# A change to a kernel

A Trainium2 kernel in Tile for eight cores. Each change is traced through the code before it is run; then its result is given, and at the end why.

## The inputs

From the reference program:

~~~python
kernel_name = 'mk_metaformer_d1_conv_nchw384_r2_16ce35'
~~~

The reference program's inputs, by name, type and shape, before any split over the cores:

~~~text
x: bfloat16 [16, 192, 32, 32]
L0_conv_temperature: bfloat16 [8, 1, 1]
L0_conv_qkv_w: bfloat16 [576, 192]
L0_conv_qkv_b: bfloat16 [576]
L0_conv_proj_w: bfloat16 [192, 192]
L0_conv_proj_b: bfloat16 [192]
L0_ffn_gate_w: bfloat16 [192, 4]
L0_ffn_gate_b: bfloat16 [4]
L0_ffn_w1: bfloat16 [4, 192, 768]
L0_ffn_b1: bfloat16 [4, 768]
L0_ffn_w2: bfloat16 [4, 768, 192]
L0_ffn_b2: bfloat16 [4, 192]
~~~

## The kernel

This version passes the check below. Parts that the changes do not touch are left out, as marked.

~~~python
import math
from concourse import bass, mybir
from concourse.masks import make_identity
BF = mybir.dt.bfloat16
F32 = mybir.dt.float32
I32 = mybir.dt.int32
ACT = mybir.ActivationFunctionType
OP = mybir.AluOpType
AX = mybir.AxisListType
ET = mybir.EngineType
def input_shard_spec():
    return {"x": (("core_a", "core_b", "hbm"), None, None, None)}
def kernel(tc, ins, outs):
    nc = tc.nc
    out = outs[0]
    x = ins["x"]
    p = "L0_conv_"
    f = "L0_ffn_"
    PE, DVE, SC, POOL, SP = nc.tensor, nc.vector, nc.scalar, nc.gpsimd, nc.sync
    with (
        tc.sbuf_pool(name="const", bufs=1) as cp,
        tc.sbuf_pool(name="work", bufs=2) as wk,
        tc.sbuf_pool(name="small", bufs=4) as sm,
        tc.sbuf_pool(name="probs", bufs=6) as pp,
        tc.psum_pool(name="ps_s", bufs=3) as ps_s,
        tc.psum_pool(name="ps_o", bufs=1) as ps_o,
        tc.psum_pool(name="ps_m", bufs=1) as ps_m,
        tc.manual_schedule(engines={ET.PE, ET.Activation, ET.DVE, ET.Pool}),
    ):
        SC.preload_act_table(ACT.Abs_reciprocal_sqrt)
        xs = [cp.tile([96, 2, 1024], BF, name=f"x{b}") for b in range(2)]
        xv = [x[b].rearrange("(t p) h w -> p t (h w)", p=96) for b in range(2)]
        wq = cp.tile([96, 6, 192], BF, name="wq")
# ... lines 34 to 38 left out
        braw = cp.tile([128, 2], BF, name="braw")
        DVE.memset(braw[:], 0.0)
        traw = cp.tile([128, 1], BF, name="traw")
# ... lines 42 to 48 left out
        temp1 = cp.tile([128, 8], BF, name="temp1")
# ... lines 50 to 53 left out
        qkvb = cp.tile([128, 384], BF, name="qkvb")
        SP.dma_start(out=qkvb[:], in_=ins[p + "qkv_b"][0:384].unsqueeze(0).broadcast_to([128, 384]))
        SP.dma_start(out=xs[1][:], in_=xv[1])
        wp = cp.tile([96, 2, 192], BF, name="wp")
        SP.dma_start(out=wp[:], in_=ins[p + "proj_w"].rearrange("(t p) c -> p t c", p=96))
        ident = cp.tile([128, 128], BF, name="ident")
        wTp = cp.tile([96, 2, 2, 4, 32], BF, name="wTp")
        blk = cp.tile([128, 128], BF, name="blk")
        ones = cp.tile([96, 96], BF, name="ones")
        eps6 = cp.tile([96, 1], F32, name="eps6")
# ... lines 64 to 66 left out
        DVE.memset(wTp[:], 0.0)
        POOL.memset(blk[:], 0.0)
        for h in range(4):
            POOL.memset(blk[32 * h : 32 * h + 24, 32 * h : 32 * h + 32], 1.0)
        id24 = ident[:].rearrange("p (h d) -> p h d", d=32)[:, :, 24:25]
        POOL.tensor_copy(blk[:].rearrange("p (h d) -> p h d", d=32)[:, :, 24:25], id24)
        state = {"due": 0, "set": [], "more": 0, "bank": "m", "sent": -1}
        def mis(shape, dt, name):
            if state["bank"] == "s":
                return ps_s.tile(shape, dt, name=name, tag="s")
            return ps_m.tile(shape, dt, name=name, tag="m")
        def rsqrt(dst, src, shape, tag):
            y0 = sm.tile(shape, F32, name="y0", tag=tag + "y0", bufs=1)
            a = sm.tile(shape, F32, name="ra", tag=tag + "ra", bufs=1)
            y1 = sm.tile(shape, F32, name="y1", tag=tag + "y1", bufs=1)
            def guess():
                DVE.tensor_scalar(y0[:].bitcast(I32), src.bitcast(I32), -0.5, float(0x5F3759DF), OP.mult, OP.add)
            def it(cur, nxt):
                DVE.scalar_tensor_tensor(a[:], cur, -0.5, cur, OP.mult, OP.mult)
                DVE.tensor_tensor(a[:], a[:], src, OP.mult)
                DVE.scalar_tensor_tensor(nxt, a[:], 1.5, cur, OP.add, OP.mult)
            return [lambda: (guess(), it(y0[:], y1[:])), lambda: it(y1[:], dst)]
        warm = cp.tile([128, 512], BF, name="warm")
        DVE.memset(warm[:], 0.0)
        wps = ps_o.tile([128, 512], F32, name="wps", tag="o")
        for i in range(8):
            PE.matmul(wps[:], warm[:, 0:128], warm[:], start=i == 0, stop=i == 7)
        def busy(n):
            for _ in range(n):
                PE.matmul(wps[:], warm[:, 0:128], warm[:], start=True, stop=True)
        wsum = sm.tile([96, 6], F32, name="wsum", bufs=1)
        wmean = sm.tile([96, 6], F32, name="wmean", bufs=1)
        wc = cp.tile([96, 6, 192], BF, name="wc")
        wT = cp.tile([96, 2, 576], BF, name="wT")
        def centre(ts, t0, n):
            DVE.tensor_reduce(wsum[:, t0 : t0 + n], wq[:, t0 : t0 + n, :], AX.X, OP.add)
            DVE.tensor_scalar(wmean[:, t0 : t0 + n], wsum[:, t0 : t0 + n], 1.0 / 192, None, OP.mult)
            for t in ts:
                DVE.tensor_scalar(wc[:, t, :], wq[:, t, :], wmean[:, t : t + 1], None, OP.subtract)
        centre((0, 2), 0, 4)
        psA = ps_m.tile([96, 2, 2, 96], BF, name="psA", tag="m")
# ... lines 108 to 110 left out
        xsq = cp.tile([96, 2, 1024], BF, name="xsq0", tag="hT1")
        xn = cp.tile([96, 2, 1024], BF, name="xn", tag="hT0")
# ... lines 113 to 119 left out
        for hf in range(2):
            sl = slice(hf * 512, hf * 512 + 512)
            s = ps_s.tile([96, 2, 512], F32, name="lnps", tag="s")
# ... lines 123 to 127 left out
        m2 = [wk.tile([96, 512], F32, name="m2", tag="uqb") for _ in range(2)]
        var = [wk.tile([96, 512], F32, name="var", tag="urn") for _ in range(2)]
        rstd0 = [wk.tile([96, 512], BF, name="rstd0", tag="osb") for _ in range(2)]
        m24 = cp.tile([128, 1], F32, name="m24")
        DVE.tensor_reduce(m24[:], id24, AX.XY, OP.add)
        tv = cp.tile([128, 1], F32, name="tv")
        DVE.tensor_copy(tv[:], traw[:])
        bv2 = cp.tile([128, 2], F32, name="bv2")
        DVE.tensor_copy(bv2[:], braw[:])
        na = cp.tile([128, 1], F32, name="na")
        DVE.scalar_tensor_tensor(na[:], tv[:], -1.0, tv[:], OP.mult, OP.min)
        tm = cp.tile([128, 1], F32, name="tm")
        DVE.tensor_scalar(tm[:], tv[:], -1.0, 1.0, OP.mult, OP.add)
        bqo = cp.tile([128, 1], F32, name="bqo")
        bsq = cp.tile([128, 2], F32, name="bsq")
        tq = cp.tile([128, 1], F32, name="tq")
# ... lines 144 to 146 left out
        tempf = cp.tile([128, 8], F32, name="tempf")
        DVE.tensor_copy(tempf[:], temp1[:])
        tabs = cp.tile([128, 8], F32, name="tabs")
        DVE.scalar_tensor_tensor(tabs[:], tempf[:], -1.0, tempf[:], OP.mult, OP.max)
        tneg = cp.tile([128, 8], F32, name="tneg")
        DVE.tensor_scalar(tneg[:], tabs[:], -1.0, None, OP.mult)
        tflag = cp.tile([1, 2], F32, name="tflag")
        DVE.tensor_reduce(tflag[:, 0:1], tabs[0:1, :], AX.X, OP.max)
        tflagi = cp.tile([1, 1], I32, name="tflagi")
# ... lines 156 to 163 left out
        m24n = cp.tile([128, 1], F32, name="m24n")
# ... lines 165 to 179 left out
        qkT = [cp.tile([128, 4, 1024], BF, name=f"qkT{b}") for b in range(2)]
        def unit_a(w, hf):
            sl = slice(hf * 512, hf * 512 + 512)
            s = ps_s.tile([128, 2, 512], F32, name="un", tag="s")
# ... lines 184 to 191 left out
            sq = wk.tile([128, 512], BF, name="usq", tag="usq")
            SC.activation(sq[:], s[:, 0, :], ACT.Square, bias=bsq[:, w : w + 1])
            qb = wk.tile([128, 512], F32, name="uqb", tag="uqb")
# ... lines 195 to 199 left out
        def unit_b(w, hf, u):
            s, sq, qb = u
            sl = slice(hf * 512, hf * 512 + 512)
            PE.matmul(s[:, 1, :], blk[:], sq[:], start=True, stop=True)
            rn = wk.tile([128, 512], F32, name="urn", tag="urn")
            SC.activation(rn[:], s[:, 1, :], ACT.Abs_reciprocal_sqrt)
            DVE.scalar_tensor_tensor(qkT[0][:, 2 * w, sl], rn[:], 1e12, qb[:], OP.min, OP.mult)
        def wt_prep(ts, dst):
            ps = ps_m.tile([96, 2, 2, 96], BF, name="wps", tag="m")
            for cc in range(2):
                for i, t in enumerate(ts):
                    PE.transpose(ps[:, cc, i, :], wc[:, t, cc * 96 : (cc + 1) * 96], ident[0:96, 0:96])
            for cc in range(2):
                DVE.tensor_copy(dst(cc), ps[:, cc, :, :])
# ... lines 214 to 229 left out
        va = [cp.tile([128, 8, 8, 32], BF, name=f"va{b}") for b in range(2)]
        for b in range(2):
            POOL.memset(va[b][:, :, :, 24:32], 0.0)
            POOL.memset(va[b][:, :, :, 24:25], 1.0)
        qkn = cp.tile([128, 8, 4, 4, 32], BF, name="qkn")
        POOL.memset(qkn[:, :, :, :, 24:32], 0.0)
        POOL.memset(qkn[:, :, 2:4, :, 24:25], 1.0)
        sel4 = cp.tile([128, 4], BF, name="sel4")
        POOL.tensor_copy(sel4[:].unsqueeze(2), id24)
        gwa = cp.tile([128, 4], BF, name="gwa")
        gwb = cp.tile([128, 4], BF, name="gwb")
        gwr = cp.tile([128, 4], BF, name="gwr")
        POOL.memset(gwb[:], 0.0)
        SP.dma_start(out=gwa[:], in_=ins[f + "gate_w"][0:128, :])
        SP.dma_start(out=gwb[0:63, :], in_=ins[f + "gate_w"][128:191, :])
        SP.dma_start(out=gwr[:], in_=ins[f + "gate_w"][191:192, :].broadcast_to([128, 4]))
        w1x = cp.tile([128, 3, 4, 3, 128], BF, name="w1x")
        wrow = cp.tile([128, 4, 768], BF, name="wrow", tag="every0")
# ... lines 248 to 250 left out
        for e in range(4):
            for u in range(2):
                for i in range(3):
                    r = (64, 0)[i] if u == 1 and i < 2 else 64 * i
                    n = 63 if i == 2 else 64
                    SP.dma_start(
                        out=w1x[64 * u : 64 * u + n, i, e, :, :],
# ... lines 258 to 261 left out
        pb = cp.tile([128, 192], BF, name="pb")
        POOL.memset(pb[:], 0.0)
        SP.dma_start(out=pb[24:25, :], in_=ins[p + "proj_b"][:].unsqueeze(0))
        bv = cp.tile([128, 2, 128], BF, name="bv")
        POOL.memset(bv[:], 0.0)
        for g in range(2):
            for h in range(4):
                o = 384 + g * 96 + h * 24
                SP.dma_start(
                    out=bv[32 * h : 32 * h + 24, g, 24:25], in_=ins[p + "qkv_b"][o : o + 24].unsqueeze(1)
                )
        w2 = cp.tile([128, 4, 6, 192], BF, name="w2")
        for e in range(4):
            SP.dma_start(out=w2[:, e, :, :], in_=ins[f + "w2"][e].rearrange("(k p) c -> p k c", p=128))
        b2b = cp.tile([16, 4, 192], BF, name="b2b")
        POOL.memset(b2b[:], 0.0)
        for t in range(4):
            SP.dma_start(out=b2b[4 * t : 4 * t + 4, t, :], in_=ins[f + "b2"][:, :])
        aT = [cp.tile([128, 2, 512], BF, name=f"aT{k}") for k in range(2)]
        yt = cp.tile([128, 4, 384], BF, name="yt")
        POOL.memset(yt[:, :, 319:320], 1.0)
        POOL.memset(yt[:, :, 383:384], 1.0)
        yT = [cp.tile([128, 3, 512], BF, name="yT0")]
        x1 = [cp.tile([128, 4, 192], F32, name=f"x1_{k}", tag=f"x1_{k % 3}") for k in range(4)]
        hT = {}
        gat = [cp.tile([128, 4, 4], F32, name=f"gat{k}") for k in range(4)]
        pw = cp.tile([128, 2, 192], BF, name="pw")
        gws = {}
        def prep_wt(ts, g):
            def go():
                for t in ts:
                    if t % 2:
                        DVE.tensor_scalar(wc[:, t, :], wq[:, t, :], wmean[:, t : t + 1], None, OP.subtract)
                ps = mis([96, 2, 2, 96], BF, "wps")
                for cc in range(2):
                    for i, t in enumerate(ts):
                        PE.transpose(ps[:, cc, i, :], wc[:, t, cc * 96 : (cc + 1) * 96], ident[0:96, 0:96])
                for cc in range(2):
                    dst = wT[:, cc, 0:384].rearrange("p (w g o) -> p w g o", w=2, g=2)[:, :, g, :]
                    DVE.tensor_copy(dst, ps[:, cc, :, :])
            return go
        def prep_offsets():
            for t in range(8):
                POOL.tensor_copy(qkn[:, t, 0:2, :, 24], tneg[:].rearrange("p (g h) -> p g h", g=2))
        def prep_proj():
            wpp = cp.tile([96, 2, 8, 32], BF, name="wpp")
            POOL.memset(wpp[:], 0.0)
            DVE.tensor_copy(wpp[:, :, :, 0:24], wp[:].rearrange("p t (h d) -> p t h d", d=24))
            ps = mis([128, 2, 192], BF, "wps")
# ... lines 311 to 316 left out
                    )
            DVE.tensor_copy(pw[:], ps[:])
        def prep_bias():
            ps = mis([128, 192], F32, "wps")
            for g in range(2):
                PE.matmul(ps[:], bv[:, g, :], pw[:, g, :], start=g == 0, stop=g == 1)
            t = sm.tile([128, 192], F32, name="pbt", bufs=1)
            DVE.tensor_tensor(t[:], ps[:], pb[:], OP.add)
            DVE.tensor_tensor(pw[:, 0, :], pw[:, 0, :], t[:], OP.add)
        def prep_w1(e, u, i, eng):
            wr = wrow[:, e, :].rearrange("p (j u q) -> p u j q", u=2, q=128)
            sl = slice(64 * u, 64 * u + (63 if i == 2 else 64))
            eng.tensor_tensor(w1x[sl, i, e, :, :], w1x[sl, i, e, :, :], wr[sl, u, :, :], OP.subtract)
        def prep_gates():
            ga = sm.tile([128, 4], F32, name="ga", bufs=1)
            DVE.tensor_tensor(ga[:], gwa[:], gwr[:], OP.subtract)
            hi = cp.tile([128, 4], BF, name="gahi")
            DVE.tensor_copy(hi[:], ga[:])
            lo = cp.tile([128, 4], BF, name="galo")
            DVE.tensor_tensor(lo[:], ga[:], hi[:], OP.subtract)
            gb = sm.tile([64, 4], F32, name="gb", bufs=1)
            DVE.tensor_tensor(gb[:], gwb[0:64, :], gwr[0:64, :], OP.subtract)
            bb = cp.tile([128, 4], BF, name="gbb")
            DVE.memset(bb[:], 0.0)
            DVE.tensor_copy(bb[0:64, :], gb[:])
            gl = cp.tile([64, 4], BF, name="gblo")
# ... lines 343 to 345 left out
            zr = cp.tile([1, 4], BF, name="gbz")
# ... lines 347 to 349 left out
        class Qk:
            def __init__(self, b):
                self.b = b
                self.qk = cp.tile([128, 8, 4, 96], BF, name=f"qk{b}", tag="qk")
                self.n2 = cp.tile([128, 4, 8, 4], F32, name=f"n2{b}", tag="n2")
                self.rn = cp.tile([128, 4, 8, 4], F32, name=f"rn{b}", tag="rn")
                self.rstd = cp.tile([128, 8], F32, name=f"rstd{b}", tag="rstd")
                self.red = []
            def square(self):
                self.x2 = cp.tile([96, 2, 1024], BF, name=f"xsq{self.b}", tag="hT1")
                for h in range(2):
                    sl = slice(h * 512, (h + 1) * 512)
                    POOL.tensor_tensor(self.x2[:, :, sl], xs[1][:, :, sl], xs[1][:, :, sl], OP.mult)
            def stats(self):
                ps = mis([128, 8, 4], F32, "stps")
                for t in range(8):
                    sl = slice(t * 128, (t + 1) * 128)
                    for cc in range(2):
                        PE.matmul(ps[:, t, 0:2], xs[1][:, cc, sl], ones[:, 0:2], start=cc == 0, stop=cc == 1)
                    for cc in range(2):
                        PE.matmul(ps[:, t, 2:4], self.x2[:, cc, sl], ones[:, 0:2], start=cc == 0, stop=cc == 1)
                self.st = sm.tile([128, 8, 4], F32, name="stsb", bufs=1)
                DVE.tensor_copy(self.st[:], ps[:])
            def stats_items(self):
                v2 = sm.tile([128, 8], F32, name="v2")
                def go():
                    mu = sm.tile([128, 8], F32, name="mu", bufs=1)
                    DVE.tensor_scalar(mu[:], self.st[:, :, 0], 1.0 / 192, None, OP.mult)
                    mu2 = sm.tile([128, 8], F32, name="mu2", bufs=1)
                    DVE.tensor_tensor(mu2[:], mu[:], mu[:], OP.mult)
                    vr = sm.tile([128, 8], F32, name="vr", bufs=1)
                    DVE.scalar_tensor_tensor(vr[:], self.st[:, :, 2], 1.0 / 192, mu2[:], OP.mult, OP.subtract)
                    DVE.tensor_scalar(v2[:], vr[:], 0.0, 1e-6, OP.max, OP.add)
                return [go] + rsqrt(self.rstd[:], v2[:], [128, 8], "st")
            def part(self, ts, runs, gs):
# ... lines 385 to 401 left out
                for j, t in enumerate(ts):
# ... lines 403 to 409 left out
                    sqt = wk.tile([128, n, 96], BF, name="sqt", tag="sqt", bufs=4)
                    DVE.tensor_tensor(sqt[:], dst, dst, OP.mult)
                    self.red.append((t, gs, sqt))
            def reduce(self, left=0):
                while len(self.red) > left:
                    t, gs, sqt = self.red.pop(0)
                    DVE.tensor_reduce(
                        self.n2[:, gs, t, :], sqt[:].rearrange("p g (h d) -> p g h d", d=24), AX.X, OP.add
                    )
            def norm_items(self, gs):
                n = len(range(4)[gs])
                nn = sm.tile([128, n, 8, 4], F32, name="nn", tag=f"nn{n}", bufs=1)
                rs = self.rs = sm.tile([128, n, 8, 4], F32, name="rs", tag=f"rs{n}", bufs=1)
                def floor():
                    self.reduce()
                    DVE.tensor_scalar(nn[:], self.n2[:, gs, :, :], 1e-24, None, OP.max)
                def fin():
                    for i, g in enumerate(range(4)[gs]):
                        if g < 2:
                            tb = tempf[:, 4 * g : 4 * g + 4].unsqueeze(1).broadcast_to([128, 8, 4])
                            DVE.tensor_tensor(rs[:, i, :, :], rs[:, i, :, :], tb, OP.mult)
                return [floor] + rsqrt(rs[:], nn[:], [128, n, 8, 4], f"nr{n}") + [fin]
            def scale(self, t, gs, eng):
                for i, g in enumerate(range(4)[gs]):
                    eng.tensor_tensor(
                        qkn[:, t, g, :, 0:24],
                        self.qk[:, t, g, :].rearrange("p (h d) -> p h d", d=24),
                        self.rs[:, i, t, :].unsqueeze(2).broadcast_to([128, 4, 24]),
                        OP.mult,
                    )
            def trans(self, j, gs):
                n = len(range(4)[gs])
                ps = mis([128, n, 512], BF, "tps")
                for i, g in enumerate(range(4)[gs]):
                    for t in range(4):
                        PE.transpose(
                            ps[:, i, t * 128 : (t + 1) * 128],
                            qkn[:, j * 4 + t, g, :, :].rearrange("p h d -> p (h d)"),
                            ident[:],
                        )
                DVE.tensor_copy(qkT[self.b][:, gs, j * 512 : (j + 1) * 512], ps[:])
            def v(self, ts):
# ... lines 452 to 462 left out
                for j, t in enumerate(ts):
                    i = ps[:, j, :].rearrange("p (h d) -> p h d", d=24)
                    DVE.tensor_scalar(va[1][:, t, :, 0:24], i, self.rstd[:, t : t + 1], None, OP.mult)
            def job(self, runs, gs, trs, per):
                n = len(range(4)[gs])
                its = []
                for t in range(0, 8, per):
                    def go(ts=tuple(range(t, t + per))):
                        self.part(ts, runs, gs)
                        self.reduce(2)
                    its.append((96 * n * per, -9, go, 1.35))
                for fn, us in zip(self.norm_items(gs), (1.1, 0.9, 0.7, 0.2)):
                    its.append((0, -2, fn, us))
                for j in range(2):
                    for t in (j * 4 + 1, j * 4, j * 4 + 3, j * 4 + 2):
                        us = 0.2 if t % 2 else 0.17 * n
                        its.append((0, -2, lambda t=t: self.scale(t, gs, POOL if t % 2 else DVE), us))
                    tr = []
                    for i, tr_ in enumerate(trs):
                        gap = 0.3 * n if i == 0 else -2
                        tr.append((512 * len(range(4)[tr_]), gap, lambda j=j, tr_=tr_: self.trans(j, tr_), 0.6))
                    if j == 1:
                        tr.append((0, -9, lambda: setattr(self, "done", True), 0.0))
                    its.append((0, -9, lambda tr=tr: (end.update(tr=end["part"]), qs["tr"].extend(tr)), 0.0))
                return its
        mx = cp.tile([128, 8, 8], F32, name="mx")
        mxb = cp.tile([128, 8, 8], BF, name="mxb")
        def fallback(b, gs, nts):
            with tc.If(flag != 0):
                for g in gs:
                    for hh in range(4):
                        h = 4 * g + hh
                        r = slice(32 * hh, 32 * hh + 24)
                        for nt in nts:
                            ps = ps_s.tile([128, 2, 512], F32, name="mps", tag="s")
                            for m in range(2):
                                PE.matmul(
                                    ps[:, m, :],
                                    qkT[b][r, g, nt * 128 : (nt + 1) * 128],
                                    qkT[b][r, 2 + g, m * 512 : (m + 1) * 512],
                                    start=True,
                                    stop=True,
                                )
                            DVE.tensor_reduce(mx[:, h, nt : nt + 1], ps[:], AX.XY, OP.max)
                            DVE.tensor_scalar(mxb[:, h, nt : nt + 1], mx[:, h, nt : nt + 1], -1.0, None, OP.mult)
                for g in gs:
                    for nt in nts:
                        sl = slice(nt * 128, (nt + 1) * 128)
                        em = wk.tile([128, 4, 32], BF, name="emx", tag="usq")
                        DVE.memset(em[:], 0.0)
                        DVE.tensor_copy(em[:, :, 24], mxb[:, 4 * g : 4 * g + 4, nt])
                        ps = ps_s.tile([128, 128], F32, name="eps", tag="s")
                        PE.matmul(ps[:], em[:].rearrange("p h d -> p (h d)"), ident[:], start=True, stop=True)
                        DVE.scalar_tensor_tensor(
                            qkT[b][:, g, sl], qkT[b][:, g, sl], m24n[:, 0:1], ps[:], OP.mult, OP.add
                        )
        back, pend, now_seq = [], [], [0]
        qs = {key: [] for key in ("v0", "prep", "tr", "proj", "norm", "gate", "stat", "part", "v", "ffn2")}
        end = {key: 0.0 for key in qs}
        fs = {"T": 0.0, "D": 0.0, "cols": 0, "tol": 0.2}
        KEEP = (800, 800)
        def dve(us):
            us *= 1.0 if now_seq[0] < 3 else 0.9
            fs["D"] = max(fs["D"], fs["T"]) + us
            return fs["D"]
        def head(key):
            lst = qs[key]
            return lst[0] if lst and end[key] + lst[0][1] <= fs["T"] + fs["tol"] else None
        def run(key):
            c, gap, fn, us = qs[key].pop(0)
            if us:
                end[key] = dve(us)
            fn()
        def free_items(ahead=1.0):
            for key in qs:
                while head(key) and head(key)[0] == 0 and (fs["D"] - fs["T"] < ahead or head(key)[3] == 0):
                    run(key)
        def pick(keys=None):
            for key in keys or qs:
                it = head(key)
                if it and it[0] and (key != "ffn2" or fs["D"] - fs["T"] < 2.2):
                    fs["cols"] += it[0]
                    run(key)
                    return True
            return False
        def slot(two=False, base=0.9, least=1.9, keys=None):
            fs["cols"] = 0
            if back:
                back.pop(0)()
            pick(keys)
            if two:
                state["bank"] = "s"
                pick()
                state["bank"] = "m"
            free_items(1.6 if now_seq[0] < 3 else 3.2)
            fs["T"] += max(least, base + fs["cols"] / 1700)
        def keep(dst):
            while fs["cols"] < KEEP[now_seq[0] < 4]:
                n = min(512, KEEP[now_seq[0] < 4] - fs["cols"])
                PE.matmul(dst[:, 0:n], warm[:, 0:128], warm[:, 0:n], start=True, stop=True, skip_group_check=True)
                fs["cols"] += n
        def burn(n):
            ps = ps_s.tile([128, 512], F32, name="dps", tag="s")
            for _ in range(n):
                PE.matmul(ps[:], warm[:, 0:128], warm[:], start=True, stop=True, skip_group_check=True)
        banks_all = ["m", "s", "s", "s"]
        def wide(n=1, keys=None):
            for _ in range(n):
                banks_all.append(banks_all.pop(0))
                state["bank"] = banks_all[-1]
                fs["cols"] = 0
                if now_seq[0] > 3:
                    fs["tol"] = 0.1
                    free_items(2.0)
                if not pick(keys):
                    fs["T"] += 0.3
                state["bank"] = "m"
                if now_seq[0] < 4:
                    free_items(2.0)
                else:
                    fs["tol"] = 0.7
                fs["T"] += fs["cols"] / 1700
        def left(keys):
            return [it for key in keys for it in qs[key] if it[0]]
        def finish(keys):
            while any(qs[key] for key in keys):
                wide(1, keys)
        def pv(st, mt, pts):
            blk, b, g, o, done = st
            if mt == 0:
                o = st[3] = ps_o.tile([128, 512], F32, name="o", tag="o")
            n = blk[2] * 128
            w = 4 // blk[2]
            for u in range(w):
                for h in range(4):
                    PE.matmul(
                        o[32 * h : 32 * h + 32, 0:n],
                        va[b][:, mt + u, g * 4 + h, :],
                        pts[h // 2][:, h % 2, u * n : u * n + n],
                        start=mt + u == 0,
                        stop=mt + u == 7,
                        skip_group_check=True,
                    )
            if mt + w == 8:
                osb = wk.tile([128, 512], BF, name="osb", tag="osb")
                DVE.tensor_copy(osb[:, 0:n], o[:, 0:n])
                done(osb)
        def flush(n=1):
            while pend and n:
                pv(*pend.pop(0))
                n -= 1
        def quad(b, blk, g, mt, st):
            s_, t0, nt = blk
            q0 = (s_ % 2) * 512 + t0 * 128
            n = nt * 128
            tiles = [ps_s.tile([128, 2, 512], F32, name="s", tag="s") for _ in range(2)]
            keep(tiles[0][:, 0, :])
            for u in range(4 // nt):
                for j in range(2):
                    for hp in (1, 0):
                        r = slice(32 * (2 * hp + j), 32 * (2 * hp + j) + 25)
                        PE.matmul(
                            tiles[hp][:, j, u * n : u * n + n],
                            qkT[b][r, 2 + g, (mt + u) * 128 : (mt + u + 1) * 128],
                            qkT[b][r, g, q0 : q0 + n],
                            start=True,
                            stop=True,
                            skip_group_check=True,
                        )
            pts = []
            for hp in range(2):
                pt = pp.tile([128, 2, 512], BF, name="pt", tag="pt")
                SC.activation(pt[:], tiles[hp][:], ACT.Exp)
                pts.append(pt)
            two = now_seq[0] >= 4 and (len(left(("norm", "proj", "gate"))) > 1 or len(left(("ffn2",))) > 5)
            if now_seq[0] >= 8:
                two = two or len(left(("norm", "proj", "gate", "ffn2"))) > 8 - 4 * (now_seq[0] - 8) - mt // 2
            if state["due"]:
                two = len(left(state["set"])) + state["more"] > state["due"]
                state["due"] -= 1
            if len(pend) >= 2:
                flush()
            pend.append((st, mt, pts))
            slot(two)
            if mt == 0 and len(pend) == 2 and now_seq[0] >= 3:
                flush()
        def norm_items(blk, g, osb):
# ... lines 650 to 652 left out
            def den():
                ps = mis([128, 4 * nt], F32, "dnps")
                for nt_ in range(nt):
                    PE.matmul(
                        ps[:, nt_ * 4 : nt_ * 4 + 4],
                        osb[:, nt_ * 128 : (nt_ + 1) * 128],
                        sel4[:],
                        start=True,
                        stop=True,
                    )
                r = sm.tile([128, 16], F32, name="rden", bufs=2)
                DVE.reciprocal(r[:, 0 : 4 * nt], ps[:])
                rb = cell["r"] = wk.tile([128, 16, 32], BF, name="rdenb", tag="rdenb")
# ... lines 666 to 668 left out
            def mul():
                ps = mis([128, n], F32, "bcps")
                for t in range(nt):
                    PE.matmul(
                        ps[:, t * 128 : (t + 1) * 128],
                        cell["r"][:, t * 4 : t * 4 + 4, :].rearrange("p h d -> p (h d)"),
                        ident[:],
                        start=True,
                        stop=True,
                    )
                DVE.tensor_tensor(aT[s_ % 2][:, g, c0 : c0 + n], osb[:, 0:n], ps[:], OP.mult)
            return [(100, 0.1, den, 0.55), (128 * nt, 0.1, mul, 0.15 * nt)]
        def proj_items(blk):
            s_, t0, nt = blk
            b, nh = s_ // 2, s_ % 2
            id_ = f"{s_}{t0}"
            mv = cp.tile([128, nt, 2], F32, name=f"mv{id_}", tag=f"mv{nt}")
            rs = cp.tile([128, nt], F32, name=f"rsn{id_}", tag=f"rsn{nt}")
            a, y, xr = aT[s_ % 2], yt, x1[s_]
            def proj(t):
# ... lines 689 to 707 left out
                for j in range(2):
                    st = sm.tile([128, 6], F32, name="st")
                    DVE.bn_stats(st[:], xr[:, t0 + t + j, :])
                    DVE.bn_aggr(mv[:, t + j, :], st[:])
            ve = sm.tile([128, nt], F32, name="ve", tag=f"ve{nt}")
            def var_eps():
                DVE.tensor_scalar(ve[:], mv[:, :, 1], 1e-5, None, OP.add)
            def norm(t):
                eng = DVE
                for c0, d0, n in ((0, 0, 128), (128, 256, 63)):
                    eng.tensor_scalar(
                        y[:, t0 + t, d0 : d0 + n],
                        xr[:, t0 + t, c0 : c0 + n],
                        mv[:, t, 0:1],
                        rs[:, t : t + 1],
                        OP.subtract,
                        OP.mult,
                    )
            def dup(t):
                t2 = slice(t0 + t, t0 + t + 2)
                eng = DVE if blk == (3, 2, 2) else POOL
                eng.tensor_copy(y[:, t2, 128:192], y[:, t2, 64:128])
                eng.tensor_copy(y[:, t2, 192:256], y[:, t2, 0:64])
                eng.tensor_copy(y[:, t2, 320:383], y[:, t2, 256:319])
            def tr(c0, n):
                ps = mis([128, n, nt * 128], BF, "trps")
                for cc in range(n):
                    for t in range(nt):
                        PE.transpose(
                            ps[:, cc, t * 128 : (t + 1) * 128],
                            y[:, t0 + t, (c0 + cc) * 128 : (c0 + cc + 1) * 128],
                            ident[:],
                        )
                DVE.tensor_copy(yT[s_ % 2][:, c0 : c0 + n, t0 * 128 : (t0 + nt) * 128], ps[:])
# ... lines 742 to 753 left out
        def gate_items(blk):
# ... lines 755 to 758 left out
            def tmp(shape, name):
                return sm.tile(shape, F32, name=name, tag=f"{name}{nt}", bufs=2)
            def gates():
                ps = mis(b3, F32, "gps")
                for t in range(nt):
                    sl = slice((t0 + t) * 128, (t0 + t + 1) * 128)
                    PE.matmul(ps[:, t, :], yT[s_ % 2][:, 0, sl], gws["a"][:], start=True, stop=False)
                    PE.matmul(ps[:, t, :], yT[s_ % 2][:, 0, sl], gws["al"][:], start=False, stop=False)
                    PE.matmul(ps[:, t, :], yT[s_ % 2][:, 2, sl], gws["b"][:], start=False, stop=True)
                gs = cell["s"] = tmp(b3, "gs")
                DVE.tensor_copy(gs[:], ps[:])
            def g1():
                gs = cell["s"]
                m1 = tmp([128, nt], "m1")
                DVE.tensor_reduce(m1[:], gs[:], AX.X, OP.max)
                sc = cell["c"] = tmp(b3, "sc")
                DVE.tensor_tensor(sc[:], gs[:], m1[:].unsqueeze(2).broadcast_to(b3), OP.subtract)
            def tanh():
                th = cell["th"] = tmp(b3, "th")
                SC.activation(th[:], cell["c"][:], ACT.Tanh, scale=0.5)
            def ex():
                th = cell["th"]
                a = tmp(b3, "exa")
                DVE.tensor_scalar(a[:], th[:], -1.0, 1.0, OP.mult, OP.add)
                r = tmp(b3, "exr")
                DVE.reciprocal(r[:], a[:])
                e = cell["e"] = tmp(b3, "ex")
                DVE.scalar_tensor_tensor(e[:], th[:], 1.0, r[:], OP.add, OP.mult)
            def g1b():
                sc = cell["c"]
                s2 = tmp(b3, "s2")
                DVE.tensor_scalar(s2[:], sc[:], 0.0, -3.0e38, OP.is_ge, OP.mult)
                s3 = tmp(b3, "s3")
                DVE.tensor_tensor(s3[:], s2[:], sc[:], OP.add)
                m2_ = tmp([128, nt], "m2_")
                DVE.tensor_reduce(m2_[:], s3[:], AX.X, OP.max)
                mk = tmp(b3, "mk")
                DVE.tensor_tensor(mk[:], sc[:], m2_[:].unsqueeze(2).broadcast_to(b3), OP.is_ge)
                cell["k"] = mk
            def g2():
                ex, mk = cell["e"], cell["k"]
                em = tmp(b3, "em")
                DVE.tensor_tensor(em[:], mk[:], ex[:], OP.mult)
                se = tmp([128, nt], "se")
                DVE.tensor_reduce(se[:], ex[:], AX.X, OP.add)
                cell["m"], cell["d"] = em, se
            def g2b():
                em, se = cell["m"], cell["d"]
                sme = tmp([128, nt], "sme")
                DVE.tensor_reduce(sme[:], em[:], AX.X, OP.add)
                dn = tmp([128, nt], "dn")
                DVE.scalar_tensor_tensor(dn[:], se[:], 1e-9, sme[:], OP.mult, OP.add)
                rd = tmp([128, nt], "rd")
                DVE.reciprocal(rd[:], dn[:])
                DVE.tensor_tensor(
                    gk[:, t0 : t0 + nt, :], em[:], rd[:].unsqueeze(2).broadcast_to(b3), OP.mult
                )
            def g3():
                gb = sm.tile([128, 4 * nt], BF, name="gb", tag=f"gb{nt}", bufs=2)
                DVE.tensor_copy(gb[:], gk[:, t0 : t0 + nt, :].rearrange("p t e -> p (t e)"))
                ps = mis([4 * nt, 128], BF, "gtps")
                PE.transpose(ps[:], gb[:], ident[:])
                gT = gTs[blk] = cp.tile([16, 128], BF, name=f"gT{s_}{t0}", tag=f"gT{len(gTs) % 2}")
                DVE.tensor_copy(gT[0 : 4 * nt, :], ps[:])
            its = [(150, 0.1, gates, 0.2), (0, -2, g1, 0.4), (0, -2, g1b, 0.9), (0, -0.5, tanh, 0.01)]
            its += [(0, 1.0, ex, 0.6), (0, -2, g2, 0.3), (0, -2, g2b, 0.9), (100, 0.1, g3, 0.3)]
            return its + [(0, -9, lambda: half_done(blk), 0.0)]
        halves = {}
        def half_done(blk):
            halves[blk] = halves.get(blk, 0) + 1
            if halves[blk] == 2:
                qs["ffn2"].extend(ffn2_items(blk))
        def ffn1_chunk(blk, c):
            s_, t0, nt = blk
            n, c0 = nt * 128, t0 * 128
            if c == 0 and t0 == 0:
                while s_ > 1 and s_ - 2 not in sent_all:
                    wide()
                hT[s_] = cp.tile([128, 24, 512], BF, name=f"hT_{s_}", tag=f"hT{s_ % 2}")
            s = ps_s.tile([128, 2, 512], F32, name="s", tag="s")
# ... lines 839 to 855 left out
        sent_all = []
        gTs = {}
        def ffn2(blk, t, es, defer=False):
            s_ = blk[0]
            if s_ not in ots:
                ots[s_] = cp.tile([128, 4, 192], BF, name=f"ot{s_}", tag="ot", bufs=2)
            ps = mis([128, len(es), 192], F32, "f2ps")
            sl = slice(t * 128, (t + 1) * 128)
            for i, e in enumerate(es):
                for q in range(6):
                    PE.matmul(
# ... lines 867 to 870 left out
                        stop=q == 5,
                        skip_group_check=True,
                    )
            def evac():
                for i, e in enumerate(es):
                    dst = ots[s_][:, t, :] if e == 3 else x1[s_][:, t, :]
                    DVE.scalar_tensor_tensor(
                        dst, ps[:, i, :], gat[s_][:, t, e : e + 1], x1[s_][:, t, :], OP.mult, OP.add
                    )
            if defer:
                return evac
            tmp = wk.tile([128, len(es), 192], F32, name="f2t", tag="uqb")
            gk = gat[s_][:, t, es[0] : es[-1] + 1].unsqueeze(2).broadcast_to([128, len(es), 192])
            DVE.tensor_tensor(tmp[:], ps[:], gk, OP.mult)
            for i, e in enumerate(es):
                dst = ots[s_][:, t, :] if e == 3 else x1[s_][:, t, :]
                POOL.tensor_tensor(dst, tmp[:, i, :], x1[s_][:, t, :], OP.add)
        def fin(blk, t0, n):
            s_, b0, nt = blk
            ps = mis([96, 2, n * 128], F32, "trps")
            for t in range(n):
                for cc in range(2):
                    c = slice(cc * 96, (cc + 1) * 96)
                    dst = ps[:, cc, t * 128 : (t + 1) * 128]
                    PE.matmul(dst, ots[s_][:, t0 + t, c], ident[:], start=True, stop=False, skip_group_check=True)
                    PE.matmul(
                        dst,
                        b2b[0 : 4 * nt, t0 + t - b0, c],
                        gTs[blk][0 : 4 * nt, :],
                        start=False,
                        stop=True,
                        skip_group_check=True,
                    )
            send(s_, ps, t0 * 128, n * 128)
        def ffn2_items(blk):
            s_, t0, nt = blk
            items = []
            for t in range(t0, t0 + nt):
                items += [(1150, -9, lambda t=t, e=e: ffn2(blk, t, (e, e + 1)), 0.6) for e in (0, 2)]
                if t % 2:
                    items.append((600, 1.3, lambda t=t: fin(blk, t - 1, 2), 0.5))
            items.append((0, -9, lambda: sent_all.append(s_), 0.0))
            return items
        ov = out.rearrange("(r b) (c p) h w -> b p r c (h w)", b=2, p=96)
        def send(k, ps, c0, n):
            b, nh = k // 2, k % 2
            i = state["sent"] = state["sent"] + 1
            mine = cp.tile([96, 2, n], BF, name=f"mine{i}", tag=f"mine{i % 2}")
            every = cp.tile([96, 8, 2, n], BF, name=f"every{i}", tag=f"every{i % 2}")
            DVE.tensor_copy(mine[:], ps[:])
            with tc.collective(replica_groups=[list(range(8))], shared_outs=[every[:]], sems=1) as cc:
                (recv,) = cc.sems
                cc.remote_dma_broadcast_einops(every[:], mine[:], remote_sem=recv, repeat="R p c f -> S p R c f")
                cc.wait_inc(recv, 16, acquire=[every[:]])
            for c in range(2):
                SP.dma_start(out=ov[b, :, :, c, nh * 512 + c0 : nh * 512 + c0 + n], in_=every[:, :, c, :])
        q0, q1 = Qk(0), Qk(1)
        yT.append(cp.tile([128, 3, 512], BF, name="yT1", tag="qk"))
        odd = slice(1, 4, 2)
        def spawn(key, lst):
            return (0, -9, lambda: qs[key].extend(lst), 0.0)
        def v_items(q):
            return [(450, -9, lambda t=t: q.v((t, t + 1)), 0.6) for t in range(0, 8, 2)]
        qs["v0"] += [(c, min(i, 1) * 0.5, fn, us) for i, (c, gap, fn, us) in enumerate(v_items(q0))]
        qs["part"] += [(300, -9, prep_wt((1, 3), 1), 0.8), (0, -9, prep_offsets, 0.0)]
        qs["part"] += q0.job([(1, 1), (3, 1)], odd, [odd], 2)
        q0.done = False
        parts1 = q1.job([(0, 4)], slice(0, 4), [slice(2, 4), slice(0, 2)], 1)
        def start_b1():
            end["stat"] = end["prep"] = fs["T"]
            qs["stat"] += [(0, -9, q1.square, 0.01), (300, -9, prep_wt((0, 2), 0), 0.5), (700, 4.5, q1.stats, 0.1)]
            qs["stat"] += [(0, -2, fn, us) for fn, us in zip(q1.stats_items(), (0.9, 0.9, 0.7))]
            qs["stat"] += [spawn("part", parts1), spawn("v", v_items(q1))]
            qs["prep"] += [(400, 11, prep_proj, 0.8), (400, 0.1, prep_bias, 0.5), (0, -9, prep_gates, 1.0)]
            for e in range(4):
                for u in range(2):
                    for i in range(3):
                        eng = POOL
                        back.append(lambda e=e, u=u, i=i, eng=eng: prep_w1(e, u, i, eng))
        ready, ready_ = [], []
        def admit():
            if ready and ready[0] == (3, 0, 2):
                ready_.append(ready.pop(0))
                qs["gate"].extend(gate_items((3, 0, 2)))
        def after(blk, g):
            def done(osb):
                end["norm"] = max(end["norm"], dve(0.6))
                qs["norm"].extend(norm_items(blk, g, osb))
                if g == 1:
                    qs["norm"].append((0, -9, lambda: start_proj(blk), 0.0))
            def start_proj(blk):
                end["proj"] = max(end["proj"], end["norm"])
                qs["proj"].extend(proj_items(blk))
                qs["proj"].append((0, 0.1, lambda: ready.append(blk), 0.0))
            return done
        light = [key for key in qs if key != "ffn2"]
        def ffn_block(blk):
            qs["gate"].extend(gate_items(blk))
            for c in range(12):
                ffn1_chunk(blk, c)
                if c:
                    flush()
                    slot(base=1.0, least=1.1, keys=light)
            half_done(blk)
        blocks = [(0, 0, 4), (1, 0, 4), (2, 0, 4), (3, 0, 2), (3, 2, 2)]
        seq = [(0, 0), (1, 0), (0, 1), (1, 1), (2, 0), (2, 1), (3, 0), (3, 1), (4, 0), (4, 1)]
        set0 = ("v0", "part", "tr")
        set1 = ("stat", "part", "tr", "v")
        for i, (k, g) in enumerate(seq):
            now_seq[0] = i
            blk = blocks[k]
            s_, t0, nt = blk
            b = s_ // 2
            if i == 0:
                fallback(0, (0,), range(8))
                state.update(due=16, set=set0, more=30)
            elif i == 2:
                while not q0.done:
                    wide(1, ("tr",))
                burn(2)
                fallback(0, (1,), range(8))
                state.update(due=16, set=set1 + ("prep", "norm", "proj"), more=30)
            elif i == 4:
                finish(set1)
                burn(2)
                fallback(1, (0, 1), range(8))
            elif i == 3:
                fs["tol"] = 0.7
            st = [blk, b, g, None, after(blk, g)]
            for mt in range(0, 8, 4 // nt):
                quad(b, blk, g, mt, st)
                if (i, mt) == (0, 5):
                    start_b1()
                if ready and ready[0][0] < 3 and not back and i >= 4 and len(left(("gate", "ffn2"))) < (2 if i < 8 else 9):
                    ffn_block(ready.pop(0))
                admit()
        def go(key, bank="m"):
            while qs[key] and not qs[key][0][0]:
                run(key)
            state["bank"] = bank
            if qs[key]:
                run(key)
            state["bank"] = "m"
            while qs[key] and not qs[key][0][0]:
                run(key)
        def f2(blk, t, es, bank):
            state["bank"] = bank
            r = ffn2(blk, t, es, True)
            state["bank"] = "m"
            return r
        A, B = blocks[3:]
        while A not in ready_:
            if ready and ready[0][0] < 3:
                ffn_block(ready.pop(0))
            admit()
            wide()
        finish(("norm", "proj", "gate"))
        banks = ["m", "s"]
        chunks = [lambda c=c: ffn1_chunk(A, c) for c in range(6)]
        fill = [lambda: go("ffn2", banks[0]) for _ in left(("ffn2",))]
        second = [lambda t=t, e=e: ffn2(A, t, (e, e + 1)) for e in (0, 2) for t in (0, 1)]
        second.append(lambda: fin(A, 0, 2))
        def filler():
            banks.append(banks.pop(0))
            if fill:
                fill.pop(0)()
            elif chunks:
                chunks.pop(0)()
            elif second:
                state["bank"] = banks[0]
                second.pop(0)()
                state["bank"] = "m"
        flush(9)
        filler()
        go("norm")
        filler()
        go("norm")
        filler()
        go("proj")
        while chunks:
            chunks.pop(0)()
        go("proj")
        filler()
        qs["gate"].extend(gate_items(B))
        go("gate")
        for c in range(6):
            ffn1_chunk(B, c)
            filler()
            if c == 4:
                while fill or second:
                    filler()
        f2(B, 2, (0, 1), "m")()
        f2(B, 3, (0, 1), "s")()
        f2(B, 2, (2, 3), "m")()
        go("gate", "s")
        f2(B, 3, (2, 3), "m")()
        fin(B, 2, 2)
~~~

## The check

Each version is built for the chip and then run in the instruction-level simulator with its race detector on. The run must end, and the outputs must be finite and agree with the reference within bounds. A version can fail by a data race, a semaphore race, a deadlock, NaN or inf, wrong values, a read of memory that it has not written, or a refusal by the build. The simulator fills memory that was never written with NaN and refuses most reads of bytes that still belong to an earlier tile. Tile gives a tile its slot at its first write; tiles of one tag take their slots in the order in which the code first writes them, while other ready work may be reordered; a deadlock over slots is found when the kernel is built.

## Change 1, to the kernel above

~~~diff
--- before.py
+++ after.py
@@ -518,6 +518,7 @@
                         )
         back, pend, now_seq = [], [], [0]
         qs = {key: [] for key in ("v0", "prep", "tr", "proj", "norm", "gate", "stat", "part", "v", "ffn2")}
+        light = [key for key in qs if key != "ffn2"]
         end = {key: 0.0 for key in qs}
         fs = {"T": 0.0, "D": 0.0, "cols": 0, "tol": 0.2}
         KEEP = (800, 800)
@@ -552,7 +553,7 @@
             pick(keys)
             if two:
                 state["bank"] = "s"
-                pick()
+                pick(light)
                 state["bank"] = "m"
             free_items(1.6 if now_seq[0] < 3 else 3.2)
             fs["T"] += max(least, base + fs["cols"] / 1700)
@@ -634,9 +635,7 @@
                 pt = pp.tile([128, 2, 512], BF, name="pt", tag="pt")
                 SC.activation(pt[:], tiles[hp][:], ACT.Exp)
                 pts.append(pt)
-            two = now_seq[0] >= 4 and (len(left(("norm", "proj", "gate"))) > 1 or len(left(("ffn2",))) > 5)
-            if now_seq[0] >= 8:
-                two = two or len(left(("norm", "proj", "gate", "ffn2"))) > 8 - 4 * (now_seq[0] - 8) - mt // 2
+            two = now_seq[0] >= 4 and (len(left(("norm", "proj", "gate"))) > 1)
             if state["due"]:
                 two = len(left(state["set"])) + state["more"] > state["due"]
                 state["due"] -= 1
@@ -963,7 +962,6 @@
                 qs["proj"].extend(proj_items(blk))
                 qs["proj"].append((0, 0.1, lambda: ready.append(blk), 0.0))
             return done
-        light = [key for key in qs if key != "ffn2"]
         def ffn_block(blk):
             qs["gate"].extend(gate_items(blk))
             for c in range(12):
~~~

### Trace

1. The hunks, in order.
- `light` is moved up, next to `qs`. It is a list of the same nine keys and touches no memory.
- In `slot`, the second `pick()` becomes `pick(light)`. It decides what is emitted under bank "s" (tag "s").
- In `quad`, `two` loses its `ffn2` count and the whole `now_seq[0] >= 8` clause.
- The old `light` is removed.

No tile, shape or semaphore is edited. Only the emission order of `ffn2` and light items moves.

2. Is `light` bound before its first use? It is built from `qs` on the preceding line, so it has nine keys without "ffn2". `slot` and `ffn_block` run later and both see that name. `pick(light)` loops over keys that exist. This closes.

3. What slows down? `ffn2_items` for nt=4 gives 8 items of 1150 columns and 2 of 600. Before, a quad could emit two while more than 5 were left. Now the first `pick(keys)` takes one, and only when no light key has a head with columns, since "ffn2" is last in `qs`. The listed engines run in program order under `manual_schedule`, so an ordering that emits a tag's next owner before the old owner's last reader can deadlock. Plain tiles overwritten early would give wrong values. Several such reuses follow.

4. Rough trips. `start_b1` comes at (0,5) and queues 24 `back` items, one popped per slot: 3 in the rest of i=0, then 8 in each of i=1 and i=2, and the last 5 in i=3. So `not back` holds by i=4. `ffn_block` of block 0 falls early in i=4, with 11 light slots for block 1's norm and proj. Its ten `ffn2` items then take about ten quads, to the middle of i=5. The condition `< 2` then admits block 1. Its ten items share i=5, i=6 and early i=7 with block 2's norm and proj, which now get a second pick when more than one is left. Block 2 is admitted around i=7. The count for `proj_items` is partly left out, so a slip of a few quads cannot be excluded.

5. Can hT be reused too early? `hT_2` shares "hT0" with `hT_0`, and `hT_3` shares "hT1" with `hT_1`. `while s_ > 1 and s_ - 2 not in sent_all: wide()` calls `pick(None)`, which still includes "ffn2". The loop drains the old block whatever the slip. Closed by that line.

6. x1: `x1_{k % 3}` makes x1[3] follow x1[0]. x1[3] is written by proj of (3,0,2), after seq 7, hence in i=8. Block 1 was admitted only with fewer than two items left if i<8, so block 0's readers are emitted by then on the step 4 count.

7. yT: block (3,0,2) writes `yT[1]` in its `tr`, in i=8 or later. Block 1's `ffn_block` has read it in i=5 or i=6. Likewise block 2's `tr` writes `yT[0]` in i=6, after block 0's chunks in i=4.

8. gT: `gT{len(gTs) % 2}` puts A on block 1's slot. Could A's `g3` be emitted before `fin` of block 1? `admit` needs `ready[0] == (3, 0, 2)`, so block 2 has been popped. Before i=8 that demands fewer than two gate and ffn2 items left; at i>=8 up to eight are allowed, and light keys go first. With block 2 admitted near i=7 the queue of block 1 is almost empty, and A's gate chain has gaps in which "ffn2" is picked. This is a margin rather than a guard. B's `g3` takes block 2's slot, but `while fill or second: filler()` at c == 4 precedes `go("gate", "s")`, and `fill` counts every item left over.

9. The tail: more `ffn2` items now stay for `fill`. `fill` goes before `second`, so `ots[3]` follows `ots[1]` in the "ot" ring after earlier sends, and `sent` numbering keeps its order. If a `wide` inside chunk 0 eats an item, `go` tests `qs[key]` and does nothing.

10. PSUM: a second pick still takes one "s" tile after the two of `quad`, with three bufs, and each is evacuated by its own item. Fewer such picks cannot add a holder. `every0` is shared with `wrow`; its readers are the `back` items, finished before any `ffn_block`.

11. Weighing: the riskiest reuse is gT slot 1 with x1[3], both resting on the quad count of step 4. Hard guards cover hT and B's gT. The forecast is a pass, with a slot deadlock as the main alternative.

Verdict before the run: it passes the check (chance of passing: 77 in 100).

### Result

The version deadlocked.

~~~text
concourse.bass_interp.DeadlockException: Deadlock detected!
Tile gT30_3918 (needed by I-3919, InstTensorCopy from kernel.py::821) is waiting for a slot of tag 'gT1' of pool 'const' (bufs=1); all of that tag's slots are held by gT10_3041.
Tile dnps_3945 (needed by I-3946, InstMatmult from kernel.py::655) is waiting for a slot of tag 'm' of pool 'ps_m' (bufs=1); all of that tag's slots are held by gtps_3916.
If the tiles on a line above must be live at the same time, raise bufs= for their tag or give some of them another tag.
Core 0, ins I-3947, InstMatmult from kernel.py::655 deadlocked waiting for instruction I-3946, InstMatmult from kernel.py::655 to start in instruction I-3947
Core 0, ins I-3949, InstReciprocal from kernel.py::663 deadlocked waiting for instruction I-3947, InstMatmult from kernel.py::655 to complete in instruction I-3949
Core 0, ins I-3949, InstReciprocal from kernel.py::663 deadlocked waiting for instruction I-3946, InstMatmult from kernel.py::655 to complete in instruction I-3949
Core 0, ins I-3949, InstReciprocal from kernel.py::663 deadlocked waiting for instruction I-3919, InstTensorCopy from kernel.py::821 to start in instruction I-3949
Core 0, ins I-3951, InstTensorCopy from kernel.py::665 deadlocked waiting for instruction I-3949, InstReciprocal from kernel.py::663 to complete in instruction I-3951
Core 0, ins I-3953, InstMatmult from kernel.py::671 deadlocked waiting for instruction I-3951, InstTensorCopy from kernel.py::665 to complete in instruction I-3953
Core 0, ins I-3953, InstMatmult from kernel.py::671 deadlocked waiting for instruction I-3947, InstMatmult from kernel.py::655 to start in instruction I-3953
Core 0, ins I-3954, InstMatmult from kernel.py::671 deadlocked waiting for instruction I-3951, InstTensorCopy from kernel.py::665 to complete in instruction I-3954
Core 0, ins I-3954, InstMatmult from kernel.py::671 deadlocked waiting for instruction I-3953, InstMatmult from kernel.py::671 to start in instruction I-3954
[cut]
~~~

## Trying a fix

Step 8 named this reuse and its missing guard: gT30, block A's tile, waits for 'gT1', held by gT10, which block 1's fin reads. dnps on tag 'm' waits behind it through gtps. A repair can hold A's gate chain back until block 1's fins are emitted.

~~~diff
--- before.py
+++ after.py
@@ -949,5 +949,5 @@
         ready, ready_ = [], []
         def admit():
-            if ready and ready[0] == (3, 0, 2):
+            if ready and ready[0] == (3, 0, 2) and 1 in sent_all:
                 ready_.append(ready.pop(0))
                 qs["gate"].extend(gate_items((3, 0, 2)))
~~~

sent_all gains 1 only after the last fin of block 1, so every reader of gT10 is emitted before A's g3. The loop over A not in ready_ calls admit and wide, which drains ffn2, so it should end. No tile or space is added, and change 1 stays whole. A's gates may move to the tail; an order there that rests on left-out lines, or another fault hidden so far, is the remaining risk. Chance of passing: 88 in 100.

The patched version passed the check.

The pass confirms that holding A's gate chain until `1 in sent_all` ends the slot cycle; it does not show where that chain now falls, and the patched version was not run on a chip. The patch cures the fault and keeps change 1. It gives up emitting A's gates beside block (1,0,4)'s "ffn2" backlog. A third tag, with `len(gTs) % 3`, might serve instead; it takes more SBUF.

## Why change 1 failed

Under `manual_schedule` PE and DVE keep the emitted order. With one slot, the first write of a tag's next tile waits for every reader of the old tile. A reader emitted later deadlocks if it waits, through its engine's order, its data or another slot, for something behind that write. Here a `fin` of block (1,0,4) was still to come on PE. PE stood at the matmul into `dnps`, which waited for tag "m", and `gtps` held that slot until the stalled copy into `gT30` had read it. The readers are "ffn2" items and the write is a "gate" item, and `qs` orders only the items within one key. Before change 1 no line ordered the two either: `len(left(("ffn2",))) > 5`, the `now_seq[0] >= 8` clause and the unrestricted second `pick()` merely drained "ffn2" sooner.

On a chip. The build stops while the instructions are being ordered, so no program exists and nothing reaches a chip.

The trace in hindsight. Step 8 stood at the fault and passed it: "This is a margin rather than a guard." The margin came from step 4, "Its ten `ffn2` items then take about ten quads", which assumed one item per quad. `pick` has "ffn2" last and also requires `fs["D"] - fs["T"] < 2.2`, and the changed second pick can never take such an item. Step 4 also did not count that i=6 to i=9 have four quads each, since `range(0, 8, 4 // nt)` steps by 2 for nt=2.

Step 8 read that `< 9` lets block (2,0,4) in at i>=8 with up to eight items left, then called the queue "almost empty" unproved.

No step visited `finish(("norm", "proj", "gate"))` after the loop. It calls `wide(1, keys)` without "ffn2", so in the failing version it could emit A's `g3` with a backlog still queued. The `while A not in ready_` loop before it calls `ffn_block` with no bound on the queue. Whether the failing `g3` was emitted there or earlier is not shown. In the patched version A enters `ready_` only once block (1,0,4) is drained, which closes both paths.

Step 10 counted only "s" holders; the message also names "m", blocked as a consequence. Step 6 leans on the same unproved count. Step 4 miscounts the `back` pops too: `start_b1` runs after the quad at mt 5, so two slots of i=0 remain and the pops are 2, 8, 8 and 6; its conclusion that `back` is empty by i=4 stands.

To carry over. When a change to a hand-ordered schedule slows one work queue, list each tag whose slots can all be held by tiles with readers in that queue while the next first write sits in another queue. Where such a reader could end up waiting behind that write, require a line that emits the readers first, including in the tail, or give the tag enough slots; an estimated rate is neither.
